# A change to a kernel

A Trainium2 kernel in raw Bass. Each change is traced through the code before it is run; then its result is given, and at the end why.

## The inputs

From the reference program:

~~~python
kernel_name = 'mk_gnn_preln_d2_gnn_r8_e1ab3c'
~~~

The reference program's inputs, by name, type and shape:

~~~text
x: float32 [12500, 32]
src: int32 [200000]
dst: int32 [200000]
edge_attr_16: float32 [200000, 16]
L0_gnn_Wf1: float32 [80, 64]
L0_gnn_bf1: float32 [64]
L0_gnn_Wf2: float32 [64, 64]
L0_gnn_bf2: float32 [64]
L0_gnn_Wn1: float32 [64, 64]
L0_gnn_bn1: float32 [64]
L0_gnn_Wn2: float32 [64, 32]
L0_gnn_bn2: float32 [32]
~~~

## The kernel

This version passes the check below. Parts that the changes do not touch are left out, as marked.

~~~python
from contextlib import ExitStack
import concourse.bass as bass
from concourse import mybir
P = 128
F32 = mybir.dt.float32
BF16 = mybir.dt.bfloat16
I32 = mybir.dt.int32
U32 = mybir.dt.uint32
ALU = mybir.AluOpType
ACT = mybir.ActivationFunctionType
AX = mybir.AxisListType.X
N, D, E, EA, HID = 12500, 32, 200000, 16, 64
NB = -(-N // P)
U = 4
R = 4
NBP = -(-(NB + 1) // (2 * U)) * 2 * U
NG = NBP // U
W = U * R
NI = -(-(-(-E // P) + NB) // W)
J = NI * W
EP = (-(-E // P) + W) * P
NP, NC = 125, E // 125
REC = HID + 3
ACC = HID + 1
FAR = 32768
BIG = float(1 << 22)
JC = J // 4
DA, DB, HC = 13, 8, 800
EA_PARTS = 8
H3 = 3 * D
SW = 4
TW = -(-(-(-E // P)) // W)
RING = 16
RG = 8 * W
NTW = TW
assert NI % 8 == 0 and NTW % 8 == 2 and RG >= NB - 1 + 3 * U
assert E % 125 == 0 and JC <= 512 and J % 4 == 0 and NI % SW == 0 and TW < NI - SW and EP >= TW * W * P and EP // P - W < TW * W
class Chain:
    def __init__(self, eng, sem, tick=None):
        self.eng, self.sem, self.n, self.base, self.tick = eng, sem, 0, 0, tick
    def link(self, ins):
        self.n += 1
        ins.then_inc(self.sem, 1)
        return self.n
    def wait(self, mark=None):
        self.eng.wait_ge(self.sem, self.base + (self.n if mark is None else mark))
        if self.tick is not None:
            self.eng.sem_inc(self.tick, 1)
    def step(self, ins):
        self.link(ins)
        self.wait()
def bcast(ap, n):
    return ap.unsqueeze(2).broadcast_to([ap.shape[0], ap.shape[1], n])
def bcast_mid(ap, n):
    return ap.unsqueeze(1).broadcast_to([ap.shape[0], n, ap.shape[1]])
def build(nc, x, sd, ea, w12_in, w3_in, wf2e_in, wn1_in, bn1_in, wn2_in, bn2_in, out):
    with ExitStack() as ctx:
        def sb(name, shape, dt=F32):
            return ctx.enter_context(nc.sbuf_tensor(name, shape, dt))
        def sem(name):
            return ctx.enter_context(nc.semaphore(name))
        def sems(name, n):
            return [sem(f"{name}{i}") for i in range(n)]
        def dram(name, shape, dt=F32):
            return nc.dram_tensor(name, shape, dt).ap()
        by_d_sd = dram("by_d_sd", [EP, 2], I32)
        by_d_ea = dram("by_d_ea", [EA, EP])
# ... lines 68 to 70 left out
        records = dram("records", [EP, REC])
# ... lines 72 to 77 left out
        before = sb("before", [P, P])
# ... lines 79 to 86 left out
        pick_i = sb("pick_i", [DA * 8, DA, DB], I32)
        pick = sb("pick", [DA * 8, DA, DB])
        hprod = sb("hprod", [DA * 8, DB, 8])
        hsum = sb("hsum", [DA * 8, DB])
        hexp = sb("hexp", [DA * 8, DA, DB])
        ncol = sb("ncol", [NB, 1])
        tail_sd = sb("tail_sd", [P, 2], I32)
        tail_rec = sb("tail_rec", [P, REC])
        w12 = sb("w12", [P, U, P])
        w3 = sb("w3", [H3 + 1 + EA, P])
        wf2e = sb("wf2e", [ACC, HID])
        wf2T = sb("wf2T", [HID, ACC])
        wflow = sb("wflow", [ACC, 2, 2 * HID])
# ... lines 100 to 108 left out
        LN_ = NBP * D
# ... lines 110 to 125 left out
        nat = raw[:, :, :].rearrange("p k j -> p (k j)")[0:NP, 0:2 * NC].rearrange("p (c k) -> p c k", k=2)
# ... lines 127 to 130 left out
        A_, B_ = DA * HC // 2, DB * HC // 2
# ... lines 132 to 153 left out
        row_next = sb("row_next", [NP, 2], I32)
# ... lines 155 to 210 left out
        fb_posi = fb_work[:, P + 3 * EA + 2:P + 3 * EA + 3].bitcast(I32)
        fb_pos, fb_dst = fb_work[:, P + 3 * EA + 3:P + 3 * EA + 4], fb_work[:, P + 3 * EA + 4:P + 3 * EA + 5]
        fb_own, fb_own2, fb_own3, fb_own4 = sem("fb_own"), sem("fb_own2"), sem("fb_own3"), sem("fb_own4")
        fb_io, fb_row_in = sem("fb_io"), sem("fb_row_in")
        pb = [ctx.enter_context(nc.psum_tensor(f"bank{i}", [P, 512], F32)) for i in range(8)]
        x_in, w_in, nat_in = sem("x_in"), sem("w_in"), sem("nat_in")
        by_d_copied, ea_copied = sem("by_d_copied"), sem("ea_copied")
        tails_set = sem("tails_set")
        consts = sem("consts")
        pool_own, dve_own, act_own = sem("pool_own"), sem("dve_own"), sem("act_own")
        rearranged = sem("rearranged")
        var_ready, std_ready, h_ready = sem("var_ready"), sem("std_ready"), sem("h_ready")
        hs_ready, hsT_ready, hT_ready, tab_ready = sem("hs_ready"), sem("hsT_ready"), sem("hT_ready"), sem("tab_ready")
        t2s_ready, t2_written = sem("t2s_ready"), sems("t2_written", 2)
        r1_ready, r2_ready, hi_ready, mid_ready, lo_ready = sem("r1_ready"), sem("r2_ready"), sem("hi_ready"), sem("mid_ready"), sem("lo_ready")
        ones_set = sem("ones_set")
        ld_nat, gs_ready = sems("ld_nat", 8), sem("gs_ready")
        hd_ps, cmb_ready, ohd32_ready = sem("hd_ps"), sem("cmb_ready"), sem("ohd32_ready")
        b1_ready = sem("b1_ready")
        hot_ready, hist_ps, hexp_ready, ncol_ps, ncol_ready = sem("hot_ready"), sem("hist_ps"), sem("hexp_ready"), sem("ncol_ps"), sem("ncol_ready")
        first_in, lt_ready, row_ps, row_ready, rows_in = sem("first_in"), sem("lt_ready"), sem("row_ps"), sem("row_ready"), sem("rows_in")
        start_ready = sem("start_ready")
# ... lines 233 to 258 left out
        N_FULL = N // P
        N_TAIL = N - N_FULL * P
        def four(eng, row, j0, top):
            return nc.values_load_multi_w_load_instructions(
                row[0:1, bass.ds(j0, U)], engines=[eng.engine], min_val=0, max_val=top,
                skip_runtime_bounds_check_because="the schedule clamps it to this range")[1]
        def window_of(eng, row, j0, top):
            return nc.values_load_multi_w_load_instructions(
                row[0:1, bass.ds(j0, W)], engines=[eng.engine], min_val=0, max_val=top,
                skip_runtime_bounds_check_because="the schedule clamps it to this range")[1]
        def rounds(eng, body):
            body(0, True, False)
            with eng.Fori(1, NI - 1) as i:
                body(i, False, False)
            body(NI - 1, False, True)
        def rounds_of(eng, n, body):
            body(0, True, False)
            with eng.Fori(1, n - 1) as i:
                body(i, False, False)
            body(n - 1, False, True)
        def span(eng, a, b, body):
            if b - a == 1:
                body(a, False, False)
            else:
                with eng.Fori(a, b) as i:
                    body(i, False, False)
        def ea_part(c):
            n = E // EA_PARTS
            return tuple(t[:, c * n:(c + 1) * n].rearrange("f (a e) -> f a e", e=125) for t in (by_d_ea, ea))
        @block.sync
        def _(sp):
            sp.dma_start(xs[:, 0:NB, :], x.rearrange("p (b f) -> p b f", f=D)).then_inc(x_in, 16)
            sp.dma_start(nat[:, :, :], sd.rearrange("(p c) k -> p c k", p=NP)).then_inc(nat_in, 16)
            sp.dma_start(row_next[0:NP - 1, :], sd.rearrange("(p c) k -> p c k", p=NP)[1:NP, 0, :]).then_inc(nat_in, 16)
            for to, of in ((w12[:, :, :].rearrange("p u c -> p (u c)"), w12_in), (w3[:, :], w3_in), (wf2e[:, :], wf2e_in), (wn1[:, :], wn1_in),
                           (bn1c[:, :], bn1_in), (wn2[:, :, :].rearrange("p k f -> p (k f)"), wn2_in), (bn2r[:, :], bn2_in)):
                sp.dma_start(to, of).then_inc(w_in, 16)
            sp.wait_ge(tails_set, 1)
            sp.dma_start(by_d_sd[0:E, :].rearrange("(p c) f -> p (c f)", p=1600),
                         sd.rearrange("(p c) f -> p (c f)", p=1600)).then_inc(by_d_copied, 16)
            for to, of in ((by_d_sd, tail_sd[:, :]), (records, tail_rec[:, :])):
                sp.dma_start(to[E:EP - W * P, :], of[0:EP - W * P - E, :]).then_inc(by_d_copied, 16)
                sp.dma_start(to[EP - W * P:EP, :].rearrange("(t p) f -> p t f", p=P), bcast_mid(of, W)).then_inc(by_d_copied, 16)
            to, of = ea_part(0)
            sp.dma_start(to, of).then_inc(ea_copied, 16)
            sp.dma_start(by_d_ea[:, E:EP].rearrange("f (t c) -> f t c", c=HID),
                         bcast_mid(tail_rec[0:EA, 0:HID], (EP - E) // HID)).then_inc(ea_copied, 16)
            def store_t2(i, first, last):
                for k in range(2):
                    sp.wait_ge(t2s_ready, i * 2 + k + 1)
                    sp.dma_start(t2_rows[bass.ds((i * 2 + k) * (U * P), U * P), :].rearrange("(u p) f -> p u f", p=P),
                                 t2s[:, k, :, :]).then_inc(t2_written[k], 16)
            rounds_of(sp, NG // 2, store_t2)
            sp.wait_ge(sched_done, 1)
            sp.wait_ge(rearranged, 1)
            sp.wait_ge(by_d_copied, 16 * 5)
            sp.wait_ge(ea_copied, 16 * 2)
            def load_sources(i, m):
                sp.dma_start(sidx[:, m, :, :], by_d_sd[bass.ds(i * (W * P), W * P), :].rearrange("(t p) k -> p t k", p=P)).then_inc(ld_nat[m], 16)
            def load_edges(i, m, first, sources):
                if sources:
                    load_sources(i + 1, (m + 1) % 8)
                for r in range(R):
                    at = four(sp, e0[1], i * W + r * U, EP - W * P)
                    if not first:
                        sp.wait_ge(relu_ready, i * R + r + 1 - R)
                    for u in range(U):
                        sp.dma_start(rec_i[:, r, u, :], by_d_sd[bass.ds(at[u], P), :]).then_inc(ld_sd[r], 16)
                    for u in range(U):
                        sp.dma_start(cmb[H3 + 1:H3 + 1 + EA, r, u, :], by_d_ea[:, bass.ds(at[u], P)]).then_inc(ld_ea[r], 16)
            load_sources(0, 0)
            for k in range(2):
                sp.wait_ge(t2_written[k], 16 * (NG // 2))
            for m in range(8):
                load_edges(m, m, m == 0, True)
            sp.wait_ge(ea_copied, 16 * (EA_PARTS + 1))
            with sp.Fori(1, NTW // 8) as s:
                for m in range(8):
                    load_edges(s * 8 + m, m, False, True)
            for m in range(8):
                load_edges(NTW // 8 * 8 + m, m, False, m < NTW % 8 - 1)
            sp.wait_ge(sched_done, 2)
            for r in range(R):
                sp.wait_ge(sct[r], 16 * U * NI)
            def load_records(i, first, last):
                for w in range(SW):
                    at = nc.values_load_multi_w_load_instructions(
                        window[0:1, bass.ds(i * SW + w, 1)], engines=[sp.engine], min_val=0, max_val=EP - W * P,
                        skip_runtime_bounds_check_because="the schedule clamps it to this range")[1][0]
                    if not first:
                        sp.wait_ge(ssum_ready, (i * SW + w + 1) * R - SW * R)
                    sp.dma_start(srec[w], records[bass.ds(at, W * P), :].rearrange("(t p) c -> p t c", p=P)).then_inc(ld_srec[w], 16)
            rounds_of(sp, NI // SW, load_records)
            sp.wait_ge(h2_ready, 1)
            sp.dma_start(h2_rows.rearrange("(b p) f -> p b f", p=P), h[:, :, :]).then_inc(h2_written, 16)
            def load_dst(i, first, windows=SW):
                for w in range(windows):
                    if not first:
                        sp.wait_ge(gh[w], 16 * W * i)
                    sp.dma_start(didx[:, w, :, :], records[bass.ds((i * SW + w) * (W * P), W * P), HID + 1:REC].bitcast(I32)
                                 .rearrange("(t p) c -> p t c", p=P)).then_inc(ld_didx[w], 16)
# ... lines 360 to 366 left out
            sp.wait_ge(y_out, 32)
            sp.wait_ge(h2_written, 16)
            for k in range(2):
                sp.wait_ge(t2_written[k], 16 * (NG // 2))
        FB_STEPS = 15
        def rearrange_edges(pool):
            sd_cols = sd.rearrange("(p c) k -> p c k", p=NP)
            ea_cols = ea.rearrange("f (p c) -> p f c", p=NP)
            last_at = pool.to_reg(EA * EP - 1)
            last_row = pool.to_reg(E - 1)
            ea_flat = by_d_ea.rearrange("f (e o) -> (f e) o", o=1)
            own = Chain(pool, fb_own)
            own.link(nc.gpsimd.memset(fb_cum, 0.0))
            own.link(nc.gpsimd.memset(fb_pT[:, 0:1], 0.0))
# ... lines 381 to 385 left out
            def count_below(c):
                cc = Chain(pool, fb_own2, pool_tick)
                cc.base = c * 3
                pool.dma_start(fb_sd, sd_cols[:, bass.ds(c, 1), :].rearrange("p a k -> p (a k)")).then_inc(fb_row_in, 16)
                pool.wait_ge(fb_row_in, 16 * (c + 1))
                pool.sem_inc(pool_tick, 1)
                cc.step(nc.gpsimd.tensor_copy(fb_dst, fb_sd[:, 1:2]))
                cc.step(nc.gpsimd.tensor_scalar(fb_lt[:, :], thr_row[0:NP, :], fb_dst[:, 0:1], None, ALU.is_gt))
                cc.step(nc.gpsimd.tensor_tensor(fb_cum, fb_cum, fb_lt[:, :], ALU.add))
# ... lines 395 to 401 left out
            def prefix_rows(p):
                c = Chain(pool, fb_own3, pool_tick)
                c.base = p
                c.step(nc.gpsimd.tensor_tensor(fb_pT[:, bass.ds(p + 1, 1)], fb_pT[:, bass.ds(p, 1)], fb_cT[:, bass.ds(p, 1)], ALU.add))
# ... lines 406 to 409 left out
            def prefix_blocks(b):
                c = Chain(pool, fb_own4, pool_tick)
                c.base = b
                c.step(nc.gpsimd.tensor_tensor(fb_brow[:, bass.ds(b + 1, 1)], fb_brow[:, bass.ds(b, 1)], fb_trow[:, bass.ds(b, 1)], ALU.add))
# ... lines 414 to 423 left out
            def column(c):
                own = Chain(pool, fb_own, pool_tick)
                own.base = c * FB_STEPS + fixed
                pool.dma_start(fb_sd[:, :], sd_cols[:, bass.ds(c, 1), :].rearrange("p a k -> p (a k)")).then_inc(fb_ld, 16)
                pool.dma_start(fb_ea[:, :], ea_cols[:, :, bass.ds(c, 1)].rearrange("p f a -> p (f a)")).then_inc(fb_ld, 16)
                pool.wait_ge(fb_ld, 32 * (c + 1))
                pool.sem_inc(pool_tick, 1)
# ... lines 431 to 443 left out
                nc.gpsimd.indirect_dma_start(
                    out=by_d_sd, out_offset=bass.IndirectOffsetOnAxis(ap=fb_posi[:, :].bitcast(U32), axis=0),
                    in_=fb_sd[:, :], in_offset=None, bounds_check=last_row, oob_is_err=False).then_inc(fb_sc[EA // 2], 16)
                for f in range(EA):
                    nc.gpsimd.indirect_dma_start(
                        out=ea_flat, out_offset=bass.IndirectOffsetOnAxis(ap=fb_epos[:, f:f + 1].bitcast(U32), axis=0),
                        in_=fb_ea[:, f:f + 1], in_offset=None, bounds_check=last_at, oob_is_err=False).then_inc(fb_sc[f // 2], 16)
                for f in range(EA // 2):
                    pool.wait_ge(fb_sc[f], 32 * (c + 1))
                    pool.sem_inc(pool_tick, 1)
                pool.wait_ge(fb_sc[EA // 2], 16 * (c + 1))
                pool.sem_inc(pool_tick, 1)
            with pool.Fori(0, NC) as c:
                column(c)
        @block.gpsimd
        def _(pool):
            nc.gpsimd.memset(xs[:, NB:NBP, :], 0.0)
            nc.gpsimd.memset(tail_rec[:, 0:HID + 1], 0.0)
            nc.gpsimd.memset(wflow[:, :, :], 0.0)
            nc.gpsimd.memset(tail_sd[:, 0:1], 0)
            nc.gpsimd.memset(tail_sd[:, 1:2], FAR)
            nc.gpsimd.memset(tail_rec[:, HID + 1:HID + 2].bitcast(I32), FAR)
            nc.gpsimd.memset(tail_rec[:, HID + 2:HID + 3].bitcast(I32), 0).then_inc(tails_set, 1)
            own = Chain(pool, pool_own)
            nc.gpsimd.iota(iota128[:, :], [[1, P]], base=0, channel_multiplier=0, allow_small_or_imprecise_dtypes=True)
            nc.gpsimd.iota(iota_h[:, :], [[1, P]], base=0, channel_multiplier=0, allow_small_or_imprecise_dtypes=True)
            nc.gpsimd.iota(iota_blk1[:, :], [[1, NB]], base=1, channel_multiplier=0, allow_small_or_imprecise_dtypes=True)
# ... lines 471 to 479 left out
            for m, op in ((before, ALU.is_gt), (upto, ALU.is_ge), (ident, ALU.is_equal), (ident_h, ALU.is_equal), (before_h, ALU.is_gt)):
                ins = nc.gpsimd.affine_select(out=m[:, :], in_=ones[:, :], compare_op=op, fill=0.0, base=0,
                                              pattern=[[1, P]], channel_multiplier=-1)
            ins.then_inc(consts, 1)
            pool.wait_ge(viol_ready, 1)
            pool.dma_start(viol_row[:, :], viol[:, 2:3]).then_inc(viol_in, 16)
            pool.wait_ge(by_d_copied, 16 * 5)
            pool.wait_ge(flag_ready, 1)
            unsorted_edges = pool.value_load(flag[0:1, 0:1], min_val=0, max_val=1 << 20)
            with pool.If(unsorted_edges > 0):
                pool.wait_ge(ea_copied, 16 * 2)
                with nc.allow_non_contiguous_dma(reason="small"):
                    rearrange_edges(pool)
            with pool.Else():
                pool.sem_inc(pool_tick, 1)
            nc.gpsimd.memset(rec[:, :, :, HID:HID + 1], 1.0).then_inc(rearranged, 1)
            with nc.allow_non_contiguous_dma(reason="one index of each row"):
                pool.dma_start(first_i[:, :], by_d_sd[0:E, :].rearrange("(p c) k -> p c k", p=NP)[:, 0, 1:2]).then_inc(first_in, 16)
            pool.wait_ge(row_ready, 1)
            nc.gpsimd.indirect_dma_start(
                out=rows, out_offset=None, in_=by_d_sd[0:E, :].rearrange("(p c) k -> p (c k)", p=NP),
                in_offset=bass.IndirectOffsetOnAxis(ap=row_i[:, :].bitcast(U32), axis=0)).then_inc(rows_in, 16)
            for k in range(2):
                pool.wait_ge(t2_written[k], 16 * (NG // 2))
# ... lines 504 to 508 left out
            def gather_t2(s, m, r):
                if r == 0:
                    pool.wait_ge(ld_nat[m], 16 * (s + 1))
                    pool.sem_inc(pool_tick, 1)
                for u in range(U):
                    nc.gpsimd.indirect_dma_start(
                        out=ring[:, m * W + r * U + u, :], out_offset=None, in_=t2_rows,
                        in_offset=bass.IndirectOffsetOnAxis(ap=sidx[:, m, r * U + u, 0:1].bitcast(U32), axis=0)).then_inc(gat[r], 16)
            def scatter_records(i, r):
                pool.wait_ge(pos_ready, i * R + r + 1)
                pool.sem_inc(pool_tick, 1)
                pool.wait_ge(relu_ready, i * R + r + 1)
                pool.sem_inc(pool_tick, 1)
                for u in range(U):
                    nc.gpsimd.indirect_dma_start(
                        out=records, out_offset=bass.IndirectOffsetOnAxis(ap=pos[:, r, u:u + 1].bitcast(U32), axis=0),
                        in_=rec[:, r, u, :], in_offset=None, bounds_check=end, oob_is_err=False).then_inc(sct[r], 16)
            def edges(s, gathers):
                for m in range(8):
                    for r in range(R):
                        m2, r2 = m + (r + 2) // R, (r + 2) % R
                        if m2 < gathers:
                            gather_t2(s + m2 // 8, m2 % 8, r2)
                        scatter_records(s * 8 + m, r)
# ... lines 533 to 539 left out
            pool.wait_ge(sum_ready, NI * R)
            def src_one_hots(i, first, last):
                for w in range(SW):
                    pool.wait_ge(src_rows_ready, i * SW + w + 1)
# ... lines 544 to 558 left out
            def gather_h2(i, first, windows=RING):
                for w in range(windows):
                    k = w % SW
                    pool.wait_ge(ld_didx[k], 16 * (i * (RING // SW) + w // SW + 1))
                    pool.sem_inc(pool_tick, 1)
                    if not first:
                        pool.wait_ge(nsum_ready, R * (i * RING + w - RING + behind))
                        pool.sem_inc(pool_tick, 1)
                    for t in range(W):
                        nc.gpsimd.indirect_dma_start(
                            out=h2g[:, w * W + t, :], out_offset=None, in_=h2_rows,
                            in_offset=bass.IndirectOffsetOnAxis(ap=didx[:, k, t, 1:2].bitcast(U32), axis=0)).then_inc(gh[k], 16)
            gather_h2(0, True)
            with pool.Fori(1, TW // RING) as i:
                gather_h2(i, False)
            gather_h2(TW // RING, False, TW % RING)
        @block.scalar
        def _(act):
            act.wait_ge(wf2T_ps, 1)
            nc.scalar.activation(wf2T[:, :], pb[6][0:HID, 0:ACC], ACT.Copy).then_inc(wf2T_ready, 1)
            act.wait_ge(wflow_ps, 1)
            for k in range(2):
                ins = nc.scalar.activation(wflow[:, k, k * HID:(k + 1) * HID], pb[6][0:ACC, 0:HID], ACT.Copy)
            ins.then_inc(wflow_ready, 1)
            act.wait_ge(var_ready, 1)
            nc.scalar.activation(stat[:, 1, :], stat[:, 1, :], ACT.Sqrt).then_inc(std_ready, 1)
            for c in range(1, EA_PARTS):
                to, of = ea_part(c)
                act.dma_start(to, of).then_inc(ea_copied, 16)
            act.wait_ge(h_ready, 1)
            def stage_h(i, k, first):
                if not first:
                    act.wait_ge(hsT_ready, i * 2 + k - 1)
                    act.sem_inc(act_tick, 1)
                nc.scalar.activation(hs[:, k, :].rearrange("p (u f) -> p u f", u=U), h[:, bass.ds((i * 2 + k) * U, U), :], ACT.Copy).then_inc(hs_ready, 1)
            def tables(i, first, last):
                for k in range(2):
                    act.wait_ge(hsT_ready, i * 2 + k + 1)
# ... lines 597 to 618 left out
            def transposed(i, r):
                v = i * R + r + 1
                act.wait_ge(tp_ready, v)
                nc.scalar.activation(oht_h[:, r % 2, :, :].rearrange("p u n -> p (u n)"), oht_ps, ACT.Copy).then_inc(oht_ready, 1)
            def expanded(i, r):
                v = i * R + r + 1
                act.wait_ge(hd_ps, v)
                act.sem_inc(act_tick, 1)
                nc.scalar.activation(cmb[0:H3, r, :, :].rearrange("p u n -> p (u n)"), pb[1][0:H3, :], ACT.Copy).then_inc(cmb_ready, 1)
                act.wait_ge(ohd_ready, v)
                act.sem_inc(act_tick, 1)
                nc.scalar.activation(ohd[:, r % 2, :, :], ohd_h[:, r % 2, :, :], ACT.Copy).then_inc(ohd32_ready, 1)
            def hidden(i, r, first):
                v = i * R + r + 1
                act.wait_ge(pre_ready, v)
                pre = pb[2][:, :].rearrange("p (u c) -> p u c", u=U)
                if not (first and r == 0):
                    act.wait_ge(sum_ready, v - 1)
                nc.scalar.activation(rf[:, :, 0:HID], pre[:, :, 0:HID], ACT.Relu)
                if not first:
                    act.wait_ge(sct[r], 16 * U * i)
                    act.sem_inc(act_tick, 1)
                nc.scalar.copy(rec[:, r, :, HID + 1:REC].bitcast(I32), rec_i[:, r, :, :])
                nc.scalar.activation(rec[:, r, :, 0:HID], pre[:, :, HID:P], ACT.Relu).then_inc(relu_ready, 1)
            def edges(i, first, last):
                for r in range(R):
                    hidden(i, r, first)
                    if r < R - 1:
                        expanded(i, r + 1)
                    elif not last:
                        expanded(i + 1, 0)
                    if r < R - 2:
                        transposed(i, r + 2)
                    elif not last:
                        transposed(i + 1, r + 2 - R)
            transposed(0, 0)
            expanded(0, 0)
            transposed(0, 1)
            rounds(act, edges)
            def record_indices(i, first, last):
                for w in range(SW):
                    act.wait_ge(ld_srec[w], 16 * (i + 1))
                    act.sem_inc(act_tick, 1)
                    for r in range(R):
                        j0 = (i * SW + w) * W + r * U
                        at = four(act, e0[0], j0, W - 1)
                        for u in range(U):
                            ins = nc.scalar.copy(pairs[:, bass.ds(j0 + u, 1), :].rearrange("p a k -> p (a k)"),
                                                 srec[w][:, bass.ds(at[u], 1), HID + 1:REC].bitcast(I32).rearrange("p a k -> p (a k)"))
                        ins.then_inc(pair_ready, 1)
            rounds_of(act, NI // SW, record_indices)
            def nodes(i, first, last):
                for k in range(2):
                    act.wait_ge(accT_ps, i * 2 + k + 1)
                    nc.scalar.activation(accT[:, k, :], pb[k][0:ACC, :], ACT.Copy).then_inc(accT_ready, 1)
                act.wait_ge(node_ps, i + 1)
                nc.scalar.activation(nodeT, pb[2][:, :], ACT.Relu, bias=bn1c[:, :]).then_inc(node_ready, 1)
# ... lines 676 to 679 left out
        def _(pe):
            def histogram(m):
                pe.wait_ge(hot_ready, m + 1)
                for g in range(HC // 8):
                    ins = nc.tensor.matmul(pb[7][0:DA * 8, 0:DB * 8], hot_a[m][:, g, :, :].rearrange("p a k -> p (a k)"), hot_b[m][:, :, g * 8:(g + 1) * 8],
                                           start=m == 0 and g == 0, stop=m == 1 and g == HC // 8 - 1)
                ins.then_inc(hist_ps, 1)
            pe.wait_ge(consts, 1)
            pe.wait_ge(w_in, 16 * N_W)
            nc.tensor.transpose(pb[6][0:HID, 0:ACC], wf2e[:, :], ident[0:ACC, 0:ACC]).then_inc(wf2T_ps, 1)
            pe.wait_ge(wf2T_ready, 1)
            nc.tensor.matmul(pb[6][0:ACC, 0:HID], wf2T[:, :], wn1[:, :], start=True, stop=True).then_inc(wflow_ps, 1)
            pe.wait_ge(wflow_ready, 1)
            def transpose_h(i, k):
                pe.wait_ge(hs_ready, i * 2 + k + 1)
                nc.tensor.transpose(pb[k][:, 0:P], hs[:, k, :], ident[:, :]).then_inc(hsT_ready, 1)
            def tables(i, first, last):
                for k in range(2):
                    if not first:
                        pe.wait_ge(t2s_ready, i * 2 + k - 1)
                        pe.sem_inc(pe_tick, 1)
                    pe.wait_ge(hT_ready, i * 2 + k + 1)
                    for u in range(U):
                        ins = nc.tensor.matmul(pb[2 + k][:, u * P:(u + 1) * P], hT[:, k, :], w12[:, u, :], start=True, stop=True)
                    ins.then_inc(tab_ready, 1)
                if not last:
                    for k in range(2):
                        transpose_h(i + 1, k)
            def tile_counts(k):
                n = 1 - k
                pe.wait_ge(tiles_ready, n + 1)
                nc.tensor.matmul(pb[7][0:NB, 482:483], upto[0:NB, 0:NB], tile_col[:, 3:4], start=True, stop=True).then_inc(tend_ready, 1)
            def schedule(k, c):
                n = 1 - k
                w = n * (J // JC) + c
                if c == 0:
                    pe.wait_ge(ge_ready, n + 1)
                if w > 0:
                    pe.wait_ge(sched_read, w)
                cols = ge[:, c * JC:(c + 1) * JC]
                nc.tensor.matmul(pb[6][:, 0:JC], c128[:, :], cols, start=True, stop=True)
                nc.tensor.matmul(pb[7][0:1, HCOL:HCOL + JC], slack_h[:, k:k + 1], cols, start=True, stop=True).then_inc(sched_ps, 1)
# ... lines 722 to 754 left out
            def transposes(i, r):
                v = i * R + r + 1
                pe.wait_ge(ohd_ready, v)
                pe.sem_inc(pe_tick, 1)
                for u in range(U):
                    ins = nc.tensor.transpose(oht_ps[:, u * P:(u + 1) * P], ohd_h[:, r % 2, u, :], ident_h[:, :])
                ins.then_inc(tp_ready, 1)
            def expand(i, r, very_first=False):
                v = i * R + r + 1
                at = four(pe, blk[1], i * W + r * U, NB)
                if not very_first:
                    pe.wait_ge(cmb_ready, v - 1)
                    pe.sem_inc(pe_tick, 1)
                pe.wait_ge(oht_ready, v)
                pe.sem_inc(pe_tick, 1)
                for u in range(U):
                    ins = nc.tensor.matmul(pb[1][0:H3, u * P:(u + 1) * P], h3[:, bass.ds(at[u], 1), :].rearrange("p a c -> p (a c)"), oht_h[:, r % 2, u, :],
                                           start=True, stop=True)
                ins.then_inc(hd_ps, 1)
            def hidden(i, r, gathered):
                v = i * R + r + 1
                at = four(pe, gs_row, i * W + r * U, RG - 1)
                if gathered:
                    pe.wait_ge(gat[r], 16 * U * (i + 1))
                    pe.sem_inc(pe_tick, 1)
                pe.wait_ge(ld_ea[r], 16 * U * (i + 1))
                pe.sem_inc(pe_tick, 1)
                pe.wait_ge(cmb_ready, v)
                pe.sem_inc(pe_tick, 1)
                for u in range(U):
                    p = pb[2][:, u * P:(u + 1) * P]
                    nc.tensor.matmul(p, ident[:, :], ring[:, bass.ds(at[u], 1), :].rearrange("p a c -> p (a c)"), start=True, stop=False)
                    ins = nc.tensor.matmul(p, cmb[:, r, u, :], w3[:, :], start=False, stop=True)
                ins.then_inc(pre_ready, 1)
            def counts(i, r, first):
                v = i * R + r + 1
                o = ohs[:, r % 2, :, :]
                if not (first and r == 0):
                    pe.wait_ge(q_read, v - 1)
                    pe.sem_inc(pe_tick, 1)
                pe.wait_ge(ohs_ready, v)
                nc.tensor.matmul(q[:, 0:U, :], before_h[:, :], o, start=True, stop=False)
                nc.tensor.matmul(q[:, U, :], ones_h[:, :], o[:, 0, :], start=False, stop=False)
                nc.tensor.matmul(q[:, 1:U, :], ones_h[:, :], bcast_mid(o[:, 0, :], U - 1), start=False, stop=False)
                for c in range(1, U):
                    ins = nc.tensor.matmul(q[:, c + 1:U + 1, :], ones_h[:, :], bcast_mid(o[:, c, :], U - c), start=False, stop=c == U - 1)
                ins.then_inc(q_ready, 1)
            def sums(i, r, first):
                v = i * R + r + 1
                if not (first and r == 0):
                    pe.wait_ge(acc_done, v - 1)
                    pe.sem_inc(pe_tick, 1)
                pe.wait_ge(relu_ready, v)
                pe.sem_inc(pe_tick, 1)
                pe.wait_ge(ohd32_ready, v)
                for u in range(U):
                    ins = nc.tensor.matmul(pb[3][:, u * ACC:(u + 1) * ACC], ohd[:, r % 2, u, :], rf[:, u, :], start=True, stop=True)
                ins.then_inc(sum_ready, 1)
            def edges(i, first, last, gathered=True):
                for r in range(R):
                    hidden(i, r, gathered)
                    if r < R - 1:
                        expand(i, r + 1)
                    elif not last:
                        expand(i + 1, 0)
                    counts(i, r, first)
                    sums(i, r, first)
                    if r < R - 2:
                        transposes(i, r + 2)
                    elif not last:
                        transposes(i + 1, r + 2 - R)
            pe.wait_ge(ones_set, 1)
            transposes(0, 0)
            expand(0, 0, True)
            transposes(0, 1)
            edges(0, True, False)
            with pe.Fori(1, NTW) as i:
                edges(i, False, False)
            with pe.Fori(NTW, NI - 1) as i:
                edges(i, False, False, False)
            edges(NI - 1, False, True, False)
            def sum_records(i, first, last):
                for w in range(SW):
                    at = window_of(pe, e0[0], (i * SW + w) * W, W - 1)
# ... lines 839 to 852 left out
            def transpose_sums(i, k, first):
                if not first:
                    pe.wait_ge(accT_ready, i * 2 + k - 1)
                    pe.sem_inc(pe_tick, 1)
                pe.wait_ge(accs_ready, i * 2 + k + 1)
                for u in range(U):
                    ins = nc.tensor.transpose(pb[k][0:ACC, u * P:(u + 1) * P], accs[:, k, u, :], ident[:, :])
                ins.then_inc(accT_ps, 1)
            def nodes(i, first, last):
                if not first:
                    pe.wait_ge(node_ready, i)
# ... lines 864 to 904 left out
        def _(dve):
            own = Chain(dve, dve_own)
            def centre(links, src, cols, lnt):
                mean = stat[:, 0, cols]
                links.step(nc.vector.reduce_sum(mean, src[:, cols, :], axis=AX))
                links.step(nc.vector.tensor_scalar(mean, mean, 1.0 / D, None, ALU.mult))
                links.step(nc.vector.tensor_tensor(h[:, cols, :], src[:, cols, :], bcast(mean, D), ALU.subtract))
                links.step(nc.vector.tensor_tensor(lnt[:, cols, :], h[:, cols, :], h[:, cols, :], ALU.mult))
                links.step(nc.vector.reduce_sum(stat[:, 1, cols], lnt[:, cols, :], axis=AX))
            def scale_relu(var_sem, std_sem):
                nc.vector.tensor_scalar(stat[:, 1, :], stat[:, 1, :], 1.0 / D, 1e-5, ALU.mult, ALU.add).then_inc(var_sem, 1)
                dve.wait_ge(std_sem, 1)
                own.step(nc.vector.reciprocal(stat[:, 0, :], stat[:, 1, :]))
                own.step(nc.vector.tensor_tensor(h[:, :, :], h[:, :, :], bcast(stat[:, 0, :], D), ALU.mult))
                return nc.vector.tensor_scalar(h[:, :, :], h[:, :, :], 0.0, None, ALU.max)
# ... lines 920 to 924 left out
            nc.vector.tensor_scalar(pick[:, :, :], pick_i[:, :, :], 0.0, None, ALU.is_equal)
            dve.wait_ge(x_in, 16)
            dve.wait_ge(tails_set, 1)
            centre(own, xs, slice(0, NBP), ln_tmp)
            scale_relu(var_ready, std_ready).then_inc(h_ready, 1)
            dve.wait_ge(nat_in, 32)
            own.step(nc.vector.tensor_scalar(blk_i, nat[:, :, 1], 7, None, ALU.arith_shift_right))
            own.step(nc.vector.tensor_copy(nblk, blk_i))
# ... lines 933 to 944 left out
            def digit_one_hots(m):
                cols = slice(m * HC, (m + 1) * HC)
                for a in range(DA):
                    nc.vector.tensor_scalar(hot_a[m][:, :, a, :], digits[:, 0, cols].rearrange("p (g k) -> p g k", k=8), float(a), None, ALU.is_equal)
                for b in range(DB):
                    ins = nc.vector.tensor_scalar(hot_b[m][:, b, :], digits[:, 1, cols], float(b), None, ALU.is_equal)
                ins.then_inc(hot_ready, 1)
# ... lines 952 to 973 left out
            for n, k in enumerate((1, 0)):
# ... lines 975 to 978 left out
                else:
                    dve.wait_ge(hist_ps, 2)
                    own.step(nc.vector.tensor_tensor(hprod[:, :, :], hist, same[:, :, :], ALU.mult))
                    own.step(nc.vector.reduce_sum(hsum[:, :], hprod[:, :, :], axis=AX))
                    nc.vector.tensor_tensor(hexp[:, :, :], pick[:, :, :], bcast_mid(hsum[:, :], DA), ALU.mult).then_inc(hexp_ready, 1)
                    dve.wait_ge(ncol_ps, 1)
                    nc.vector.tensor_copy(ncol[:, :], pb[7][0:NB, 483:484]).then_inc(ncol_ready, 1)
# ... lines 986 to 1029 left out
            def small_of(r):
                return [small[:, r % 2, m, :] for m in range(7)]
            def dst_row(i, r):
                dloc = small_of(r)[0]
                dve.wait_ge(ld_sd[r], 16 * U * (i + 1))
                floats = chain.link(nc.vector.tensor_copy(sdf[:, r % 2, :, :], rec_i[:, r, :, :]))
                blocks = chain.link(nc.vector.tensor_scalar(sblk[:, r % 2, :], rec_i[:, r, :, 0], 7, None, ALU.arith_shift_right))
                chain.wait(floats)
                row = chain.link(nc.vector.tensor_tensor(dloc, sdf[:, r % 2, :, 1], base_row[1][:, bass.ds(i * W + r * U, U)], ALU.subtract))
                return row
            def dst_one_hot(r, row):
                dloc, clamp, valid, key, off, skey, _ = small_of(r)
                chain.wait(row)
                for u in range(U):
                    ins = nc.vector.tensor_scalar(ohd_h[:, r % 2, u, :], iota_h[:, :], dloc[:, u:u + 1], None, ALU.is_equal)
                ins.then_inc(ohd_ready, 1)
                clamped = chain.link(nc.vector.tensor_scalar(clamp, dloc, 0.0, float(P - 1), ALU.max, ALU.min))
                chain.link(nc.vector.tensor_scalar(skey, sblk[:, r % 2, :], 1.0, None, ALU.add))
                return clamped
            def src_one_hot(r, clamped):
                dloc, clamp, valid, key, off, skey, _ = small_of(r)
                chain.wait(clamped)
                chain.step(nc.vector.tensor_tensor(valid, clamp, dloc, ALU.is_equal))
                keyed = chain.link(nc.vector.tensor_tensor(key, skey, valid, ALU.mult))
                chain.link(nc.vector.tensor_scalar(off, valid, -BIG, BIG, ALU.mult, ALU.add))
                chain.wait(keyed)
                nc.vector.tensor_tensor(ohs[:, r % 2, :, :], bcast_mid(iota_blk1[:, :], U), bcast(key, NB), ALU.is_equal).then_inc(ohs_ready, 1)
            def add_step(dst, at, src, width, u):
                to = dst[:, bass.ds(at[u], 1), :].rearrange("p a c -> p (a c)")
                return nc.vector.tensor_tensor(to, to, src[:, u * width:(u + 1) * width], ALU.add)
# ... lines 1060 to 1092 left out
            per = R * (8 + 3 + 3)
            def edges(i, first, last):
                chain.n, chain.base = FRONT, i * per
                for r in range(R):
                    positions(i, r, first)
                    ahead = (i, r + 2) if r < R - 2 else None if last else (i + 1, r + 2 - R)
                    add_and_prepare(i, r, first, ahead)
                assert last or chain.n == FRONT + per, (chain.n, FRONT, per)
            for r in range(2):
                src_one_hot(r, dst_one_hot(r, dst_row(0, r)))
            FRONT = chain.n
# ... lines 1104 to 1107 left out
            AHEAD = R - 1
            def src_rows(i, w):
                cols = bass.ds((i * SW + w) * W, W)
                dve.wait_ge(pair_ready, (i * SW + w + 1) * R)
                dve.sem_inc(dve_tick, 1)
                return schain.link(nc.vector.tensor_tensor(pairs[:, cols, 0], pairs[:, cols, 0], base_row[0][:, cols], ALU.subtract))
            def src_row_one_hot(i, w, r, u):
                col = bass.ds((i * SW + w) * W + r * U + u, 1)
                ins = nc.vector.tensor_scalar(s_oh[r][:, u, :], iota128[:, :], pairs[:, col, 0], None, ALU.is_equal)
                if u == DVE_HOT[-1]:
                    ins.then_inc(soh_ready, 1)
            def records_summed(i, first, last):
                schain.n = 0
                added = None
# ... lines 1122 to 1156 left out
            def stage_sums(i, k, first):
                if not first:
                    dve.wait_ge(accT_ps, i * 2 + k - 1)
                    dve.sem_inc(dve_tick, 1)
                nc.vector.tensor_copy(accs[:, k, :, :], acc[:, bass.ds((i * 2 + k) * U, U), :]).then_inc(accs_ready, 1)
# ... lines 1162 to 1167 left out
            def centre_x1(i):
                nchain.n, nchain.base = 0, i * 5
                dve.wait_ge(x1_done, (i + 1) * 2)
                dve.sem_inc(dve_tick, 1)
                centre(nchain, xs, bass.ds(i * 2 * U, 2 * U), lnt)
                assert nchain.n == 5
            def nodes(i, first, last):
                if not last:
                    for k in range(2):
                        stage_sums(i + 1, k, False)
                if not first:
                    centre_x1(i - 1)
                dve.wait_ge(outp_ps, i + 1)
                dve.sem_inc(dve_tick, 1)
                for k in range(2):
                    to = xs[:, bass.ds((i * 2 + k) * U, U), :]
                    nc.vector.tensor_tensor(to, to, pb[5][:, 0:U * 2 * D].rearrange("p (u k f) -> p u k f", u=U, k=2)[:, :, k, :], ALU.add).then_inc(x1_done, 1)
            rounds_of(dve, NG // 2, nodes)
            centre_x1(NG // 2 - 1)
# ... lines 1187 to 1189 left out
            def neighbour_one_hot(i, w, r, u):
                col = bass.ds((i * SW + w) * W + r * U + u, 1)
                ins = nc.vector.tensor_tensor(s_oh[r][:, u, :], iota128[:, :], pairs[:, col, 0].broadcast_to([P, P]), ALU.is_equal)
                if u == U - 1:
                    ins.then_inc(noh_ready, 1)
            def neighbours(i, first, last):
                gchain.n = 0
                added = None
# ... lines 1198 to 1217 left out
N_W = 7
HCOL = 64
DVE_HOT, POOL_HOT = (0, 2), (1, 3)
def kernel(**inputs):
# ... lines 1222 to 1226 left out
    first, second, edge = w["Wf1"][0:D], w["Wf1"][D:2 * D], w["Wf1"][2 * D:2 * D + EA]
# ... lines 1228 to 1231 left out
        w12[u * D:(u + 1) * D, u, :] = np.concatenate([second, first], axis=1)
    as_dst = np.concatenate([first, second], axis=1)
    twice = np.concatenate([w["bf1"], w["bf1"]])[None, :]
    wn2 = np.zeros((2 * HID, 2, D), np.float32)
    for k in range(2):
        wn2[k * HID:(k + 1) * HID, k, :] = w["Wn2"]
    laid = {"x": x.reshape(NB, P, D).transpose(1, 0, 2).reshape(P, NB * D),
            "sd": np.stack([inputs["src"], inputs["dst"]], axis=1), "ea": inputs["edge_attr_16"].T,
            "w12": w12.reshape(P, U * P), "w3": np.concatenate([as_dst, as_dst, as_dst, twice, np.concatenate([edge, edge], axis=1)], axis=0),
            "wf2e": np.concatenate([w["Wf2"], w["bf2"][None, :]], axis=0), "wn1": w["Wn1"],
            "bn1": np.concatenate([w["bn1"], w["bn1"]])[:, None], "wn2": wn2.reshape(2 * HID, 2 * D), "bn2": w["bn2"][None, :]}
    arrays, args = {}, []
    for name, a in laid.items():
        a = np.ascontiguousarray(a)
        arrays[f"in_{name}"] = a
        args.append(nc.dram_tensor(f"in_{name}", a.shape, mybir.dt.from_np(a.dtype), kind="ExternalInput").ap())
    args.append(nc.dram_tensor("out_x", (N, D), F32, kind="ExternalOutput").ap())
# ... lines 1249 to 1252 left out
~~~

## The check

Each version is built for the chip and then run in the instruction-level simulator with its race detector on. The run must end, and the outputs must be finite and agree with the reference within bounds. A version can fail by a data race, a semaphore race, a deadlock, NaN or inf, wrong values, a read of memory that it has not written, or a refusal by the build. The simulator fills memory that was never written with NaN and refuses most reads of bytes that still belong to an earlier tile.

## Change 1, to the kernel above

~~~diff
--- before.py
+++ after.py
@@ -90,7 +90,6 @@
         hsum = sb("hsum", [DA * 8, DB])
         hexp = sb("hexp", [DA * 8, DA, DB])
         ncol = sb("ncol", [NB, 1])
-        tail_sd = sb("tail_sd", [P, 2], I32)
         tail_rec = sb("tail_rec", [P, REC])
         w12 = sb("w12", [P, U, P])
         w3 = sb("w3", [H3 + 1 + EA, P])
@@ -214,7 +213,7 @@
         fb_io, fb_row_in = sem("fb_io"), sem("fb_row_in")
         pb = [ctx.enter_context(nc.psum_tensor(f"bank{i}", [P, 512], F32)) for i in range(8)]
         x_in, w_in, nat_in = sem("x_in"), sem("w_in"), sem("nat_in")
-        by_d_copied, ea_copied = sem("by_d_copied"), sem("ea_copied")
+        by_d_copied, ea_first, tail_written = sem("by_d_copied"), sem("ea_first"), sem("tail_written")
         tails_set = sem("tails_set")
         consts = sem("consts")
         pool_own, dve_own, act_own = sem("pool_own"), sem("dve_own"), sem("act_own")
@@ -223,6 +222,7 @@
         hs_ready, hsT_ready, hT_ready, tab_ready = sem("hs_ready"), sem("hsT_ready"), sem("hT_ready"), sem("tab_ready")
         t2s_ready, t2_written = sem("t2s_ready"), sems("t2_written", 2)
         r1_ready, r2_ready, hi_ready, mid_ready, lo_ready = sem("r1_ready"), sem("r2_ready"), sem("hi_ready"), sem("mid_ready"), sem("lo_ready")
+        ea_copied = sem("ea_copied")
         ones_set = sem("ones_set")
         ld_nat, gs_ready = sems("ld_nat", 8), sem("gs_ready")
         hd_ps, cmb_ready, ohd32_ready = sem("hd_ps"), sem("cmb_ready"), sem("ohd32_ready")
@@ -283,26 +283,17 @@
                 with eng.Fori(a, b) as i:
                     body(i, False, False)
         def ea_part(c):
-            n = E // EA_PARTS
-            return tuple(t[:, c * n:(c + 1) * n].rearrange("f (a e) -> f a e", e=125) for t in (by_d_ea, ea))
+            n = EP // EA_PARTS
+            return tuple(t[:, c * n:(c + 1) * n].rearrange("f (a e) -> f a e", e=n // 16) for t in (by_d_ea, ea))
         @block.sync
         def _(sp):
             sp.dma_start(xs[:, 0:NB, :], x.rearrange("p (b f) -> p b f", f=D)).then_inc(x_in, 16)
-            sp.dma_start(nat[:, :, :], sd.rearrange("(p c) k -> p c k", p=NP)).then_inc(nat_in, 16)
-            sp.dma_start(row_next[0:NP - 1, :], sd.rearrange("(p c) k -> p c k", p=NP)[1:NP, 0, :]).then_inc(nat_in, 16)
+            sp.dma_start(nat[:, :, :], sd[0:E, :].rearrange("(p c) k -> p c k", p=NP)).then_inc(nat_in, 16)
+            sp.dma_start(row_next[0:NP - 1, :], sd[0:E, :].rearrange("(p c) k -> p c k", p=NP)[1:NP, 0, :]).then_inc(nat_in, 16)
             for to, of in ((w12[:, :, :].rearrange("p u c -> p (u c)"), w12_in), (w3[:, :], w3_in), (wf2e[:, :], wf2e_in), (wn1[:, :], wn1_in),
                            (bn1c[:, :], bn1_in), (wn2[:, :, :].rearrange("p k f -> p (k f)"), wn2_in), (bn2r[:, :], bn2_in)):
                 sp.dma_start(to, of).then_inc(w_in, 16)
-            sp.wait_ge(tails_set, 1)
-            sp.dma_start(by_d_sd[0:E, :].rearrange("(p c) f -> p (c f)", p=1600),
-                         sd.rearrange("(p c) f -> p (c f)", p=1600)).then_inc(by_d_copied, 16)
-            for to, of in ((by_d_sd, tail_sd[:, :]), (records, tail_rec[:, :])):
-                sp.dma_start(to[E:EP - W * P, :], of[0:EP - W * P - E, :]).then_inc(by_d_copied, 16)
-                sp.dma_start(to[EP - W * P:EP, :].rearrange("(t p) f -> p t f", p=P), bcast_mid(of, W)).then_inc(by_d_copied, 16)
-            to, of = ea_part(0)
-            sp.dma_start(to, of).then_inc(ea_copied, 16)
-            sp.dma_start(by_d_ea[:, E:EP].rearrange("f (t c) -> f t c", c=HID),
-                         bcast_mid(tail_rec[0:EA, 0:HID], (EP - E) // HID)).then_inc(ea_copied, 16)
+            sp.dma_start(by_d_sd.rearrange("(p c) f -> p (c f)", p=EP // P), sd.rearrange("(p c) f -> p (c f)", p=EP // P)).then_inc(by_d_copied, 16)
             def store_t2(i, first, last):
                 for k in range(2):
                     sp.wait_ge(t2s_ready, i * 2 + k + 1)
@@ -311,8 +302,8 @@
             rounds_of(sp, NG // 2, store_t2)
             sp.wait_ge(sched_done, 1)
             sp.wait_ge(rearranged, 1)
-            sp.wait_ge(by_d_copied, 16 * 5)
-            sp.wait_ge(ea_copied, 16 * 2)
+            sp.wait_ge(by_d_copied, 16)
+            sp.wait_ge(ea_first, 16)
             def load_sources(i, m):
                 sp.dma_start(sidx[:, m, :, :], by_d_sd[bass.ds(i * (W * P), W * P), :].rearrange("(t p) k -> p t k", p=P)).then_inc(ld_nat[m], 16)
             def load_edges(i, m, first, sources):
@@ -331,7 +322,9 @@
                 sp.wait_ge(t2_written[k], 16 * (NG // 2))
             for m in range(8):
                 load_edges(m, m, m == 0, True)
-            sp.wait_ge(ea_copied, 16 * (EA_PARTS + 1))
+            sp.wait_ge(ea_copied, 16 * (EA_PARTS - 1))
+            sp.dma_start(records[E:EP - W * P, :], tail_rec[0:EP - W * P - E, :]).then_inc(tail_written, 16)
+            sp.dma_start(records[EP - W * P:EP, :].rearrange("(t p) f -> p t f", p=P), bcast_mid(tail_rec[:, :], W)).then_inc(tail_written, 16)
             with sp.Fori(1, NTW // 8) as s:
                 for m in range(8):
                     load_edges(s * 8 + m, m, False, True)
@@ -340,6 +333,7 @@
             sp.wait_ge(sched_done, 2)
             for r in range(R):
                 sp.wait_ge(sct[r], 16 * U * NI)
+            sp.wait_ge(tail_written, 32)
             def load_records(i, first, last):
                 for w in range(SW):
                     at = nc.values_load_multi_w_load_instructions(
@@ -370,8 +364,8 @@
                 sp.wait_ge(t2_written[k], 16 * (NG // 2))
         FB_STEPS = 15
         def rearrange_edges(pool):
-            sd_cols = sd.rearrange("(p c) k -> p c k", p=NP)
-            ea_cols = ea.rearrange("f (p c) -> p f c", p=NP)
+            sd_cols = sd[0:E, :].rearrange("(p c) k -> p c k", p=NP)
+            ea_cols = ea[:, 0:E].rearrange("f (p c) -> p f c", p=NP)
             last_at = pool.to_reg(EA * EP - 1)
             last_row = pool.to_reg(E - 1)
             ea_flat = by_d_ea.rearrange("f (e o) -> (f e) o", o=1)
@@ -460,8 +454,6 @@
             nc.gpsimd.memset(xs[:, NB:NBP, :], 0.0)
             nc.gpsimd.memset(tail_rec[:, 0:HID + 1], 0.0)
             nc.gpsimd.memset(wflow[:, :, :], 0.0)
-            nc.gpsimd.memset(tail_sd[:, 0:1], 0)
-            nc.gpsimd.memset(tail_sd[:, 1:2], FAR)
             nc.gpsimd.memset(tail_rec[:, HID + 1:HID + 2].bitcast(I32), FAR)
             nc.gpsimd.memset(tail_rec[:, HID + 2:HID + 3].bitcast(I32), 0).then_inc(tails_set, 1)
             own = Chain(pool, pool_own)
@@ -483,11 +475,12 @@
             ins.then_inc(consts, 1)
             pool.wait_ge(viol_ready, 1)
             pool.dma_start(viol_row[:, :], viol[:, 2:3]).then_inc(viol_in, 16)
-            pool.wait_ge(by_d_copied, 16 * 5)
+            pool.wait_ge(by_d_copied, 16)
             pool.wait_ge(flag_ready, 1)
             unsorted_edges = pool.value_load(flag[0:1, 0:1], min_val=0, max_val=1 << 20)
             with pool.If(unsorted_edges > 0):
-                pool.wait_ge(ea_copied, 16 * 2)
+                pool.wait_ge(ea_first, 16)
+                pool.wait_ge(ea_copied, 16 * (EA_PARTS - 1))
                 with nc.allow_non_contiguous_dma(reason="small"):
                     rearrange_edges(pool)
             with pool.Else():
@@ -574,6 +567,10 @@
             gather_h2(TW // RING, False, TW % RING)
         @block.scalar
         def _(act):
+            act.wait_ge(x_in, 16)
+            for c in range(EA_PARTS):
+                to, of = ea_part(c)
+                act.dma_start(to, of).then_inc(ea_first if c == 0 else ea_copied, 16)
             act.wait_ge(wf2T_ps, 1)
             nc.scalar.activation(wf2T[:, :], pb[6][0:HID, 0:ACC], ACT.Copy).then_inc(wf2T_ready, 1)
             act.wait_ge(wflow_ps, 1)
@@ -582,9 +579,6 @@
             ins.then_inc(wflow_ready, 1)
             act.wait_ge(var_ready, 1)
             nc.scalar.activation(stat[:, 1, :], stat[:, 1, :], ACT.Sqrt).then_inc(std_ready, 1)
-            for c in range(1, EA_PARTS):
-                to, of = ea_part(c)
-                act.dma_start(to, of).then_inc(ea_copied, 16)
             act.wait_ge(h_ready, 1)
             def stage_h(i, k, first):
                 if not first:
@@ -644,16 +638,13 @@
                 for r in range(R):
                     hidden(i, r, first)
                     if r < R - 1:
+                        transposed(i, r + 1)
                         expanded(i, r + 1)
                     elif not last:
+                        transposed(i + 1, 0)
                         expanded(i + 1, 0)
-                    if r < R - 2:
-                        transposed(i, r + 2)
-                    elif not last:
-                        transposed(i + 1, r + 2 - R)
             transposed(0, 0)
             expanded(0, 0)
-            transposed(0, 1)
             rounds(act, edges)
             def record_indices(i, first, last):
                 for w in range(SW):
@@ -814,19 +805,18 @@
                 for r in range(R):
                     hidden(i, r, gathered)
                     if r < R - 1:
+                        transposes(i, r + 1)
+                    elif not last:
+                        transposes(i + 1, 0)
+                    counts(i, r, first)
+                    if r < R - 1:
                         expand(i, r + 1)
                     elif not last:
                         expand(i + 1, 0)
-                    counts(i, r, first)
                     sums(i, r, first)
-                    if r < R - 2:
-                        transposes(i, r + 2)
-                    elif not last:
-                        transposes(i + 1, r + 2 - R)
             pe.wait_ge(ones_set, 1)
             transposes(0, 0)
             expand(0, 0, True)
-            transposes(0, 1)
             edges(0, True, False)
             with pe.Fori(1, NTW) as i:
                 edges(i, False, False)
@@ -1235,8 +1225,12 @@
     wn2 = np.zeros((2 * HID, 2, D), np.float32)
     for k in range(2):
         wn2[k * HID:(k + 1) * HID, k, :] = w["Wn2"]
+    sd = np.zeros((EP, 2), inputs["src"].dtype)
+    sd[0:E, 0], sd[0:E, 1], sd[E:EP, 1] = inputs["src"], inputs["dst"], FAR
+    ea = np.zeros((EA, EP), np.float32)
+    ea[:, 0:E] = np.asarray(inputs["edge_attr_16"]).T
     laid = {"x": x.reshape(NB, P, D).transpose(1, 0, 2).reshape(P, NB * D),
-            "sd": np.stack([inputs["src"], inputs["dst"]], axis=1), "ea": inputs["edge_attr_16"].T,
+            "sd": sd, "ea": ea,
             "w12": w12.reshape(P, U * P), "w3": np.concatenate([as_dst, as_dst, as_dst, twice, np.concatenate([edge, edge], axis=1)], axis=0),
             "wf2e": np.concatenate([w["Wf2"], w["bf2"][None, :]], axis=0), "wn1": w["Wn1"],
             "bn1": np.concatenate([w["bn1"], w["bn1"]])[:, None], "wn2": wn2.reshape(2 * HID, 2 * D), "bn2": w["bn2"][None, :]}
~~~

### Trace

**Step 1, the hunks in order.**
- SBUF `tail_sd` is dropped. Semaphores: `ea_first` and `tail_written` are new, `ea_copied` moves.
- `ea_part` now cuts `EP // 8` columns.
- `nat` and `row_next` load from `sd[0:E, :]`.
- SP loses its `tails_set` wait, the old `by_d_sd` copy, four tail DMAs and the part 0 and tail DMAs of `by_d_ea`. It gains one whole copy into `by_d_sd`.
- SP waits become `by_d_copied` 16, `ea_first` 16 and `ea_copied` 112. Two DMAs write the tail of `records` after window 7, with a `tail_written` 32 wait before `load_records`.
- `rearrange_edges` slices to E. Pool drops two memsets, and its waits change to 16, 16 and 112.
- ACT issues all eight `ea` parts first, after `x_in`.
- ACT order per step: `hidden(v)`, `transposed(v+1)`, `expanded(v+1)`.
- PE order per step: `hidden(v)`, `transposes(v+1)`, `counts(v)`, `expand(v+1)`, `sums(v)`.
- Host code pads `sd` and `ea` to EP.

**Step 2, constants and shapes.** NB = 98, W = 16, ceil(E/P) = 1563, NI = 104, TW = NTW = 98. EP = 1579·128 = 202112. `n = EP // EA_PARTS` = 25264 and `n // 16` = 1579, with 16·1579 = 25264, so the rearrange divides. Eight parts cover 202112 columns exactly. The sd copy uses p = 1579, c = 128, and both sides are [1579, 256]. The Trainium skill's DMA page sets k from the slowest dimension. 1579 is prime, so k = 1 with about 1580 descriptors, below 65,535. The copy is legal. The host arrays have shapes (EP, 2) and (16, EP), matching `by_d_sd` and `by_d_ea`. `sd[0:E, :]` splits into 125 × 1600.

**Step 3, who writes the tails now?** Rows E..EP of `by_d_sd` receive 0 and FAR from `sd[E:EP, 1] = FAR` over zeros, the values that `tail_sd` gave. `load_sources(97)` ends at row 98·2048 = 200704 < EP. An edge load ends at most at 200064 + 128. The tail columns of `by_d_ea` come from part 7, with zeros. All these bytes are written.

**Step 4, can early edge loads outrun part 0?** SP waits `ea_first` 16, incremented only by part 0, so columns below 25264 have landed. Windows 0..7 hold 128 schedule steps. With at most one 128-edge tile of advance per step, the last start is at most 127·128 = 16256 and the read ends by 16384. The schedule formula is left out. The old part 0 ended at 25000, but the bound here comes from the tile advance. Windows from 8 follow `sp.wait_ge(ea_copied, 16 * (EA_PARTS - 1))` = 112, and exactly seven DMAs increment that semaphore. Only the complete total meets the wait, so neither semaphore has an ambiguous wait.

**Step 5, the rearranging branch.** Pool waits 16 on `ea_first` and 112 on `ea_copied` before scattering into `by_d_ea`, and 16 on `by_d_copied` before that. ACT's copies wait only for `x_in`, whose sole producer is SP's first DMA. No cycle exists. SP reads after `rearranged`, which follows either branch.

**Step 6, is `tail_rec` ready without `tails_set` on SP?** Its Pool memsets precede `memset(rec...)...then_inc(rearranged, 1)`. SP waits on `rearranged` before reaching the new tail DMAs. A Q7 core starts a later instruction only after its share of the earlier one, and the later one completes when all eight cores have, so `rearranged` covers all the `tail_rec` memsets. DVE retains its own `tails_set` wait for `xs`.

**Step 7, do the `records` tail DMAs race with scatters?** The DMAs write rows 200000..200063 and 200064..202111. `tail_rec[0:64, :]` fits the first, and 16 tiles of 128 fit the second. Pool's scatters may now be in flight at the same time. `off` is `valid * -BIG + BIG`, so invalid rows move far out, while valid edges number E and have positions below E. A FAR destination has a huge `dloc`, so it is invalid. `end` and the position sum are left out. The byte sets look disjoint, but nothing orders the two queues. A detector that took a scatter as its whole tensor would object; one that follows the rows would not. This stays a residual risk. Readers of `records`, `load_records` and `load_dst`, are on SP after `tail_written` 32 and the `sct` totals.

**Step 8, PE and ACT for the first trips (v counts from 1).** PE: `transposes` 1, `expand` 1 waits `oht_ready` 1, `hidden` 1 waits `cmb_ready` 1, `transposes` 2, `counts` 1, `expand` 2 waits `cmb_ready` 1 and `oht_ready` 2, then `sums` 1. ACT: `transposed` 1, `expanded` 1, `hidden` 1 (needs `pre_ready` 1), `transposed` 2 (needs `tp_ready` 2, issued before `counts` 1), `expanded` 2 (needs `hd_ps` 2). `sums` 1 needs `relu_ready` 1 and `ohd32_ready` 1, both already produced. No circle forms.

**Step 9, a middle trip.** At v = 50, ACT `hidden` waits `sum_ready` 49, and PE issued `sums` 49 before `hidden` 50. `counts` 50 needs `q_read` 49 and `ohs_ready` 50; DVE prepares v+2 after step v, so 50 was prepared with 48. `transposes` 51 needs preparation 49, which follows `sums` 49. That is already issued, with its inputs available. The scatter guard in ACT `hidden` is for 4 steps back. Nothing waits forward.

**Step 10, the last trip.** At i = 103, r = 3, both engines skip the lookahead. `tp_ready` and `oht_ready` each total 1 + 415 = 416, as needed.

**Step 11, buffer reuse.**
- `oht_ps` is rewritten by `transposes(v+1)`. `expand(v)` has already waited `oht_ready` v.
- `oht_h` slot v%2 was read by `expand(v-1)`. ACT waited `hd_ps` v-1 inside `expanded(v-1)`.
- `pb[1]` is rewritten by `expand(v+1)` after `cmb_ready` v.
- `ohd` slot v%2 was read by `sums(v-1)`. ACT `hidden(v)` waits `sum_ready` v-1.
- `ohd_h` slot (v+1)%2 is refilled in `add_and_prepare`, partly left out. `sum_ready` v implies `ohd32_ready` v and the earlier `transposes(v)`; even `q_ready` v implies `transposes(v+1)`. A guard on either keeps its PE meaning.
- `rec_i` reuse waits `relu_ready` v-4, which leads through `cmb_ready` and `oht_ready` to `ohd_ready` of that step.

**Step 12, does a new PSUM overlap arise?** ACT can now read `oht_ps` while PE runs `counts(v)` into `q`. `q` spans 5·98·4 = 1960 bytes, whereas `oht_ps` holds 512 bf16, 1024 bytes. Together they exceed one 2048-byte bank, so a shared bank is impossible by size. `pb[3]` holds 260 fp32 of sums, 1040 bytes, and another 1024 would not fit either. `pb[1]` and `pb[2]` are full. No collision follows.

**Step 13, does the ring lose its guard?** Pool gathers v+2 after `relu_ready` v-1, overwriting tiles near 4v - 117, while readers need at least 4v - 97. PE `hidden` still waits `gat[r]`. The relation is untouched by the swap.

**Step 14, forecast.** No printed line leads to a fault. The riskiest new access is the `records` tail write beside the scatters, closed by the BIG offset for invalid rows and by `tail_written` 32 for readers. The next riskiest is the single `oht_ps`, closed by the `oht_ready` wait in `expand`. The version should pass.

Verdict before the run: it passes the check (chance of passing: 82 in 100).

### Result

The version passed the check. It also gave the right result on a Trainium2 chip.

## Why change 1 passed

A near version failed with a semaphore race:

~~~text
SemaphoreRace: SP (I-104) waits for semaphore $110 ea_copied >= 16, which can be met by Activation (I-8966) (incremented it to 16) and also by Activation (I-8973) (incremented it to 128): on hardware the wait may pass after either.
~~~

From that version to this one:

~~~diff
--- before.py
+++ after.py
@@ -214,5 +214,5 @@
         pb = [ctx.enter_context(nc.psum_tensor(f"bank{i}", [P, 512], F32)) for i in range(8)]
         x_in, w_in, nat_in = sem("x_in"), sem("w_in"), sem("nat_in")
-        by_d_copied, ea_copied, tail_written = sem("by_d_copied"), sem("ea_copied"), sem("tail_written")
+        by_d_copied, ea_first, tail_written = sem("by_d_copied"), sem("ea_first"), sem("tail_written")
         tails_set = sem("tails_set")
         consts = sem("consts")
@@ -223,4 +223,5 @@
         t2s_ready, t2_written = sem("t2s_ready"), sems("t2_written", 2)
         r1_ready, r2_ready, hi_ready, mid_ready, lo_ready = sem("r1_ready"), sem("r2_ready"), sem("hi_ready"), sem("mid_ready"), sem("lo_ready")
+        ea_copied = sem("ea_copied")
         ones_set = sem("ones_set")
         ld_nat, gs_ready = sems("ld_nat", 8), sem("gs_ready")
@@ -303,5 +304,5 @@
             sp.wait_ge(rearranged, 1)
             sp.wait_ge(by_d_copied, 16)
-            sp.wait_ge(ea_copied, 16)
+            sp.wait_ge(ea_first, 16)
             def load_sources(i, m):
                 sp.dma_start(sidx[:, m, :, :], by_d_sd[bass.ds(i * (W * P), W * P), :].rearrange("(t p) k -> p t k", p=P)).then_inc(ld_nat[m], 16)
@@ -322,5 +323,5 @@
             for m in range(8):
                 load_edges(m, m, m == 0, True)
-            sp.wait_ge(ea_copied, 16 * EA_PARTS)
+            sp.wait_ge(ea_copied, 16 * (EA_PARTS - 1))
             sp.dma_start(records[E:EP - W * P, :], tail_rec[0:EP - W * P - E, :]).then_inc(tail_written, 16)
             sp.dma_start(records[EP - W * P:EP, :].rearrange("(t p) f -> p t f", p=P), bcast_mid(tail_rec[:, :], W)).then_inc(tail_written, 16)
@@ -479,5 +480,6 @@
             unsorted_edges = pool.value_load(flag[0:1, 0:1], min_val=0, max_val=1 << 20)
             with pool.If(unsorted_edges > 0):
-                pool.wait_ge(ea_copied, 16 * EA_PARTS)
+                pool.wait_ge(ea_first, 16)
+                pool.wait_ge(ea_copied, 16 * (EA_PARTS - 1))
                 with nc.allow_non_contiguous_dma(reason="small"):
                     rearrange_edges(pool)
@@ -569,5 +571,5 @@
             for c in range(EA_PARTS):
                 to, of = ea_part(c)
-                act.dma_start(to, of).then_inc(ea_copied, 16)
+                act.dma_start(to, of).then_inc(ea_first if c == 0 else ea_copied, 16)
             act.wait_ge(wf2T_ps, 1)
             nc.scalar.activation(wf2T[:, :], pb[6][0:HID, 0:ACC], ACT.Copy).then_inc(wf2T_ready, 1)
~~~

The easiest place to break is the early start of the edge loads. SP needs only part 0 of `by_d_ea` while seven further copies are in flight. `act.dma_start(to, of).then_inc(ea_first if c == 0 else ea_copied, 16)` gives part 0 its own semaphore, so `sp.wait_ge(ea_first, 16)` is met by that DMA alone. The other wait, 16·7 = 112, is the full total of `ea_copied`, so it too has one meaning.

The near version put all eight DMAs on `ea_copied` and waited for 16. Its message names the first increment (I-8966, to 16) and the last (I-8973, to 128) as both able to meet that wait. The Trainium skill's DMA page gives the mechanism: a DMA's engines finish independently, and DMAs in flight on one semaphore can fill the count before the earlier one has landed. Message and page agree. Part 0 might then not have landed in full when `load_edges` reads it; no run shows that harm.

The original kernel also had a partial wait, `ea_copied` 32 of 144, and passed; the printed lines do not show what protected it.

The PE/ACT reorder holds because `expand` waits `oht_ready` before the next `transposes` rewrites `oht_ps`, and `transposes(v+1)` waits only for a one-hot that DVE prepared with step v-1.

The trace in hindsight. The forecast was right. Step 4 decided it: `ea_first` has one incrementer, and 112 is the complete total of seven DMAs.

Step 13 is false in its numbers: "near 4v - 117" and "at least 4v - 97". With v counted from 1, as step 8 sets, step v+2 gathers tiles 4v+4 to 4v+7 and overwrites 4v-124 to 4v-121; the oldest tile in use, 97 behind 4v-4, is 4v-101. The margin of 20 stands.

Step 2 states "so k = 1" too firmly: the DMA page lets software split a contiguous pattern first, and no run shows k.

Steps 4 (tile advance), 7 (`end`, positions), 11 (`ohd_h` guard), 12 (`oht_ps` size) and 13 (lag) leaned on left-out lines. The pass settles the tail-write doubt for the detector; the chip result was right as well.

To carry over. When a reader is to start after the first of several DMAs in flight, it is enough that this DMA has a semaphore of its own, or that every other increment of its semaphore is ordered after the wait or after this DMA's increment, and that the wait for the rest asks for their complete total.
